# A change to a kernel

A Trainium2 kernel in raw Bass. Each change is traced through the code before it is run; then its result is given, and at the end why.

## The inputs

From the reference program:

~~~python
kernel_name = 'mk_decoder_preln_d1_seqx_r8_b1de40'
~~~

The reference program's inputs, by name, type and shape:

~~~text
x: float32 [4, 256, 256]
ctx_2048: float32 [4, 256, 256]
L0_attn_w_attn: float32 [256, 384]
L0_attn_w_proj: float32 [256, 256]
L0_attn_norm_w: float32 [256]
L0_xattn_q_w: float32 [256, 256]
L0_xattn_q_b: float32 [256]
L0_xattn_k_w: float32 [256, 256]
L0_xattn_k_b: float32 [256]
L0_xattn_v_w: float32 [256, 256]
L0_xattn_v_b: float32 [256]
L0_xattn_k_img_w: float32 [256, 256]
L0_xattn_k_img_b: float32 [256]
L0_xattn_v_img_w: float32 [256, 256]
L0_xattn_v_img_b: float32 [256]
L0_xattn_o_w: float32 [256, 256]
L0_xattn_o_b: float32 [256]
L0_xattn_norm_q_w: float32 [256]
L0_xattn_norm_k_w: float32 [256]
L0_xattn_norm_k_img_w: float32 [256]
L0_ffn_gate_weight: float32 [8, 256]
L0_ffn_gate_up_weights: float32 [8, 352, 256]
L0_ffn_down_weights: float32 [8, 256, 176]
L0_ffn_shared_gate_up: float32 [704, 256]
L0_ffn_shared_down: float32 [256, 352]
~~~

## The kernel

This version passes the check below. Parts that the changes do not touch are left out, as marked.

~~~python
from contextlib import ExitStack
import concourse.bass as bass
from concourse import mybir
ALU = mybir.AluOpType
ACT = mybir.ActivationFunctionType
AX = mybir.AxisListType
F32 = mybir.dt.float32
F32R = mybir.dt.float32r
BF16 = mybir.dt.bfloat16
U32 = mybir.dt.uint32
P = 128
B, S, D = 4, 256, 256
TT = S // P
KC = D // P
NH, HD, NKV = 16, 16, 4
GQ = NH // NKV
QKV = D + 2 * NKV * HD
E, F, FS = 8, 176, 352
FT = E * F + FS
NCH = -(-FT // P)
# ... lines 21 to 27 left out
VW = 32
Q_BIAS, K_BIAS, V_BIAS, O_BIAS, Q_NORM, K_NORM, A_NORM = range(7)
class Signal:
    def __init__(self, sem, per):
        self.sem, self.per = sem, per
    def __call__(self, it, k):
        return self.sem, it * self.per + k
class Ring:
    def __init__(self, banks, ready, uses, wrap=True):
        self.banks, self.ready_sem, self.total = banks, ready, len(uses)
        self.place, last = {}, [None] * len(banks)
        for i, (key, reader) in enumerate(uses):
# ... lines 40 to 42 left out
        for key, reader in uses[:len(banks)]:
            if self.place[key][2] is None and wrap:
                self.place[key][2] = last[self.place[key][1]] + (-1,)
    def bank(self, key):
        return self.banks[self.place[key][1]]
    def ready(self, it, key):
        return self.ready_sem, it * self.total + self.place[key][0] + 1
    def wait_free(self, pe, it, key):
        if self.place[key][2] is None:
            return
        signal, k, *before = self.place[key][2]
        if before:
            if isinstance(it, int) and it == 0:
                return
# ... lines 57 to 70 stand in the diff
    out_v = a["out"].rearrange("b (t p) d -> b p t d", p=P)
    def by_row_chunk(name):
        return a[name].rearrange("(c p) n -> p c n", p=P)
    with ExitStack() as ctx:
        def sb(name, shape, dt=F32):
            return ctx.enter_context(nc.sbuf_tensor(name, shape, dt))
        def sem(name):
            return ctx.enter_context(nc.semaphore(name))
        def sig(name, per):
            return Signal(sem(name), per)
        wqkv = [sb("wqkv_" + s, [P, KC, QKV], F32R) for s in "hl"]
        wp = [sb("wp_" + s, [P, KC, D], F32R) for s in "hl"]
        wq = [sb("wq_" + s, [P, KC, D], F32R) for s in "hl"]
# ... lines 84 to 90 left out
        rows = sb("rows", [P, 7, D])
        rope_c = sb("rope_c", [P, TT, HD])
        rope_s = sb("rope_s", [P, TT, HD])
        ident = sb("ident", [P, P])
# ... lines 95 to 98 left out
        iota_e = sb("iota_e", [P, E])
        neghalf = sb("neghalf", [P, TT])
        eps = sb("eps", [P, 2, TT])
        idle = sb("idle", [P, 1])
        x_in, x1, x2 = (sb(n, [P, TT, D]) for n in ("x_in", "x1", "x2"))
        xn = sb("xn", [P, TT, D])
        xT = [sb("xT_" + s, [P, KC, S], F32R) for s in "hl"]
        fT = [sb("fT_" + s, [P, KC, S], F32R) for s in "hl"]
        ctxT = sb("ctxT", [P, KC, S])
        cT = [sb("cT_" + s, [P, KC, S], F32R) for s in "hl"]
        bn, mv = sb("bn", [P, TT, 6]), sb("mv", [P, TT, 2])
        ve, rstd = sb("ve", [P, TT]), sb("rstd", [P, TT])
        rot, rot2 = (sb(n, [P, TT, (NH + NKV) * HD]) for n in ("rot", "rot2"))
        res = sb("res", [P, TT, D])
# ... lines 113 to 121 left out
        mx = sb("mx", [P, NH, 3])
# ... lines 123 to 130 left out
        cpT = stage[0:3 * E, 0, 2 * S:2 * S + P].bitcast(BF16)
# ... lines 132 to 134 left out
        gt = sb("gt", [P, 6, TT, E])
        gm = sb("gm", [P, 3, TT])
        top, topi, topf = sb("top", [P, TT, 8]), sb("topi", [P, TT, 8], U32), sb("topf", [P, TT, 8])
        cp = sb("cp", [P, TT, 3, E], BF16)
        bank = [ctx.enter_context(nc.psum_tensor(f"bank{i}", [P, 512], F32)) for i in range(8)]
        Y = bank[7]
        w_loaded = [sem("w_loaded0"), sem("w_loaded1")]
        const_loaded, dve_const, pool_const = sem("const_loaded"), sem("dve_const"), sem("pool_const")
# ... lines 143 to 155 stand in the diff
        exp_ready, oT_ready = sig("exp_ready", 2 * NH), sig("oT_ready", 8)
        rden_ready, y_ready, yh_ready, yl_ready = sig("rden_ready", 4), sig("y_ready", 4), sig("yh_ready", 2), sig("yl_ready", 2)
        res_ready, x1_ready, x2_ready = sig("res_ready", 2), sig("x1_ready", 1), sig("x2_ready", 1)
        tanh_ready, fa_ready, fb_ready = (sig(n, NCH) for n in ("tanh_ready", "fa_ready", "fb_ready"))
        fc_ready, cb_ready = sig("fc_ready", NEC), sig("cb_ready", (NEC + 1) // 2)
# ... lines 161 to 174 stand in the diff
                    g_readers[f"{name}{kind}{g}"] = [(signal, k * NH + 4 * g + j + 1) for j in range(4)]
# ... lines 176 to 187 stand in the diff
        FR = Ring([bank[5], bank[6]], sem("f_ready"), f_uses, wrap=False)
# ... lines 189 to 194 left out
        NSMALL = len(pieces)
# ... lines 196 to 199 left out
        for c0 in range(0, NCH - 1, 3):
            c1 = min(c0 + 3, NCH - 1)
# ... lines 202 to 209 stand in the diff
        def staged(n):
# ... lines 211 to 216 left out
        CUT = {"q": (lambda t: heads(rot[:, t, 0:NH * HD]), stack, NH, QPOS),
# ... lines 218 to 222 left out
        def cut_rest(e, engine, which, it):
# ... lines 224 to 227 left out
            for t in range(TT):
                e.wait_ge(*middle_ready[which](it, t + 1))
                engine.tensor_tensor(blocks(which, t)[:, :, lpos], src(t), blocks(which, t)[:, :, mpos][:, :, 0], ALU.subtract)\
# ... lines 231 to 253 stand in the diff
            def load_piece(n):
                if n >= 2:
                    sp.wait_ge(wl_ready, n - 1)
# ... lines 257 to 261 left out
            sp.dma_start(ctxT[:], a["ctxT"][0]).then_inc(ctx_loaded.sem, 16)
            load_piece(1)
            sp.dma_start(rows[:].rearrange("p r d -> p (r d)"), a["rows"].rearrange("r d -> (r d)").partition_broadcast(P)).then_inc(const_loaded, 16)
            for dst, name in ((mask_q, "mask_q"), (mask_k, "mask_k"), (sel_exp, "sel_exp"), (iota_e, "iota_e")):
                sp.dma_start(dst[:], a[name]).then_inc(const_loaded, 16)
            for n in range(2, NPIECE):
                load_piece(n)
# ... lines 269 to 282 stand in the diff
        def _(e):
            A = nc.scalar
            def weight(n):
                e.wait_ge(w_loaded[n % 2], 16 * (n // 2 + 1))
                A.copy(pieces[n][1], staged(n)).then_inc(wh_ready, 1)
# ... lines 288 to 298 stand in the diff
                e.wait_ge(*source_ready)
                for t in range(TT):
                    A.copy(blocks(which, t)[:, :, hpos], src(t).unsqueeze(2).to_broadcast([P, nh, 3, HD])).then_inc(high_ready[which].sem, 1)
                for t in range(TT):
# ... lines 303 to 312 stand in the diff
            def sumsq(st, src, ready):
                r = RMS.index(st)
                def step(it):
                    e.wait_ge(*ready(it))
                    for t in range(TT):
                        ins = A.activation(rot2[:, t, 0:D // 2].bitcast(BF16), src(t), ACT.Square, scale=D ** -0.5, accum_out=ssq[:, r, t:t + 1])
                    ins.then_inc(ssq_ready.sem, 1)
# ... lines 320 to 322 left out
                def step(it, g):
                    for j in range(4):
                        key = (f"{st}{g}", j)
                        n = 4 * g + j + (NH if kind == "x" else 0)
                        e.wait_ge(*T.ready(it, key))
                        groups = max((n - PSLOTS) // 4 + 1, 0)
                        e.wait_ge(O.ready_sem, it * O.total + groups)
                        A.activation(prob[:, n % PSLOTS, 0:width], T.bank(key)[:, 0:width], ACT.Exp, scale=HD ** -0.5)\
                            .then_inc(exp_ready.sem, 1)
                return step
            def place_maxima(k):
                def step(it):
                    e.wait_ge(*nmT_ready(it, k + 1))
                    for r in range(3):
                        e.dma_start(QT[SW + r:SW + r + 1], nmT[r * NH:(r + 1) * NH]).then_inc(nm_placed.sem, 16)
                return step
            def y_high(kind):
                def step(it):
                    key = (kind + "_y", 0)
                    e.wait_ge(*G.ready(it, key))
# ... lines 343 to 349 stand in the diff
                     "self_proj": sumsq("self_proj", lambda t: G.bank(pb)[:, t * D:(t + 1) * D], lambda it: G.ready(it, pb)),
                     "self_nm": place_maxima(0), "x_nm": place_maxima(1), "self_attn": exps("self", S + P), "x_attn": exps("x", 2 * S), "self_y": y_high("self"), "x_y": y_high("x")}
            def ffn(it, n):
                if n < NCH:
                    r = P if CHUNKS[n] < NCH - 1 else FLAST
                    e.wait_ge(*FR.ready(it, ("gu", n)))
# ... lines 356 to 362 stand in the diff
                    j = CHUNKS[n] // 2
                    e.wait_ge(*FR.ready(it, ("cb", j)))
# ... lines 365 to 368 left out
                if 1 <= n <= NCH:
# ... lines 370 to 373 left out
                    if m >= 2:
# ... lines 375 to 381 stand in the diff
            def weight(n):
                e.wait_ge(wh_ready, n + 1)
                L.tensor_tensor(pieces[n][2], staged(n), pieces[n][1], ALU.subtract).then_inc(wl_ready, 1)
            def context_low(it):
                e.wait_ge(*ch_ready(it, 1))
# ... lines 387 to 396 stand in the diff
                def step(it):
                    e.wait_ge(*ssq_ready(it, r + 1))
                    L.tensor_tensor(ms[:, r], ssq[:, r], eps[:, 1], ALU.add).then_inc(ms_ready.sem, 1)
# ... lines 400 to 406 stand in the diff
                    m = n - 1
                    r = P if CHUNKS[m] < NCH - 1 else FLAST
                    e.wait_ge(*ah_ready(it, m + 1))
                    L.tensor_tensor(act_p[1][0:r, m % 2], act[0:r, m % 2], act_p[0][0:r, m % 2], ALU.subtract).then_inc(al_ready.sem, 1)
            L.memset(eps[:, 0], LN_EPS)
            L.memset(eps[:, 1], RMS_EPS)
# ... lines 413 to 426 stand in the diff
                        e.wait_ge(*x_loaded(it, 16))
                    else:
# ... lines 429 to 458 stand in the diff
                    V.tensor_tensor(heads(rot[:, t]), heads(ps[:, 0:n * HD]), rope_c[:, t].unsqueeze(1).to_broadcast([P, n, HD]), ALU.mult)
# ... lines 460 to 466 left out
            def ctx_kv(it):
                for t in range(TT):
                    key = ("ctx_kv", t)
                    e.wait_ge(*G.ready(it, key))
                    ps = G.bank(key)
# ... lines 472 to 477 left out
                def step(it):
                    e.wait_ge(*rms_ready(it, r + 1))
                    for t in range(TT):
                        ins = V.scalar_tensor_tensor(buf[:, t], buf[:, t], rrms[:, r, t:t + 1], rows[:, row], ALU.mult, ALU.mult)
                    ins.then_inc(normed.sem, 1)
                return step
            def evacuate(st, count, dst, ready):
                def step(it):
                    for i in range(count):
                        e.wait_ge(*G.ready(it, (st, i)))
                        out, signal = dst(i)
                        V.tensor_copy(out, G.bank((st, i))[0:SW, :].bitcast(BF16).rearrange("p (h s) -> p h s", s=S)).then_inc(signal.sem, 1)
# ... lines 490 to 506 stand in the diff
                    if kind == "self":
                        V.tensor_copy(nmx[:, 0], mx[:, :, 0])
                        V.tensor_tensor(nmx[:, 1], mx[:, :, 1], mx[:, :, 2], ALU.max).then_inc(nm_step.sem, 1)
# ... lines 510 to 521 left out
                def step(it):
                    key = (kind + "_nm", 0)
                    e.wait_ge(*G.ready(it, key))
                    V.tensor_copy(nmT[:], G.bank(key)[0:3 * NH, 0:S]).then_inc(nmT_ready.sem, 1)
# ... lines 526 to 528 left out
                def step(it, after):
                    for g in ((), (0,), (1,), (2, 3))[after]:
                        e.wait_ge(*O.ready(it, (st, g)))
                        V.tensor_copy(oT[:, g], O.bank((st, g))[:, 0:S]).then_inc(oT_ready.sem, 1)
# ... lines 533 to 547 left out
                def step(it):
                    key = (kind + "_y", 0)
                    e.wait_ge(*yh_ready(it, k + 1))
                    V.tensor_tensor(xT[1][:], two(G.bank(key)[:]), xT[0][:], ALU.subtract).then_inc(yl_ready.sem, 1)
                return step
            def self_proj(it):
# ... lines 554 to 561 left out
                V.tensor_tensor(x1[:], res[:], x_in[:], ALU.add).then_inc(x1_ready.sem, 1)
            def xq(it):
                key = ("xq", 0)
                e.wait_ge(*G.ready(it, key))
                V.tensor_tensor(res[:], two(G.bank(key)[:]), rows[:, Q_BIAS].unsqueeze(1).to_broadcast([P, TT, D]), ALU.add)\
# ... lines 567 to 579 stand in the diff
                     "self_T": evacuate("self_T", 5, lambda i: (QT[0:SW, 4 * i - 4:4 * i], QT_ready) if i else (KT_s[0:SW], KTs_ready), None),
                     "ctx_T": evacuate("ctx_T", 4, lambda i: (KT_x[0:SW, 4 * i:4 * i + 4], KTx_ready), None),
# ... lines 582 to 619 stand in the diff
                    r = P if c < NCH - 1 else FLAST
                    ps = FR.bank(("gu", n))
                    slot = act[0:r, n % 2]
                    if n == 0:
                        e.wait_ge(*FR.ready(it, ("gu", 0)))
                        V.tensor_copy(lgT[FLAST:FLAST + E, :], ps[FLAST:FLAST + E, 0:S]).then_inc(lgT_ready.sem, 1)
                    e.wait_ge(*tanh_ready(it, n + 1))
# ... lines 627 to 641 stand in the diff
            V.memset(QT[SW:P], 0.0)
# ... lines 643 to 646 left out
            e.wait_ge(dve_const, 1)
# ... lines 648 to 654 stand in the diff
                todo = [(c, i, j) for c in chunks for i, j in ((0, 0), (0, 1), (1, 0))]
                for n, (c, i, j) in enumerate(todo):
                    ins = e.matmul(out, lhs[i][0:rows_, c, lcols], rhs[j][0:rows_, c, rcols], start=first and n == 0, stop=n == len(todo) - 1,
                                   skip_group_check=True)
                return ins
            def tile(t):
                return slice(t * P, (t + 1) * P)
# ... lines 662 to 687 stand in the diff
                e.wait_ge(*cl_ready(it, 1))
# ... lines 689 to 692 left out
            def unstack(st, cuts):
                def step(it):
                    i = 0
                    for which in cuts:
                        _, stk, nh, _ = CUT[which]
# ... lines 698 to 721 left out
            def x_max(it, g):
                e.wait_ge(*QT_ready(it, 4 + g + 1))
                e.wait_ge(*KTx_ready(it, g + 1))
                for h in range(4 * g, 4 * g + 4):
# ... lines 726 to 730 left out
                    ins.then_inc(T.ready_sem, 1)
            def attn(kind):
# ... lines 733 to 738 stand in the diff
# ... lines 739 to 785 left out
                def step(it):
                    e.wait_ge(*oT_ready(it, 4 * (k + 1)))
                    for t in range(TT):
                        key = (kind + "_o", t)
                        G.wait_free(e, it, key)
                        for g in range(4):
                            ins = e.transpose(G.bank(key)[:, g * P:(g + 1) * P], oT[:, g, tile(t)], ident[:])
                        ins.then_inc(G.ready_sem, 1)
                return step
            def y_transposed(kind):
                k = 0 if kind == "self" else 1
                def step(it):
                    key = (kind + "_y", 0)
                    G.wait_free(e, it, key)
                    e.wait_ge(*y_ready(it, (k + 1) * TT))
                    for c in range(KC):
                        for t in range(TT):
                            ins = e.transpose(two(G.bank(key)[:])[:, c, tile(t)], xn[:, t, c * P:(c + 1) * P], ident[:])
# ... lines 804 to 817 stand in the diff
                     "self_max": self_max, "x_max": x_max, "self_nm": self_nm, "x_nm": x_nm,
# ... lines 819 to 831 stand in the diff
                    last = c == NCH - 1
                    FR.wait_free(e, it, key)
                    gc, uc = slice(c * P, GW if last else (c + 1) * P), slice(c * P, FT if last else (c + 1) * P)
                    ps = FR.bank(key)
                    product(ps[0:FLAST + E if last else P, 0:S], wg, gc, fT, slice(0, S), range(KC))
                    product(ps[0:FLAST if last else P, S:2 * S], wu, uc, fT, slice(0, S), range(KC)).then_inc(FR.ready_sem, 1)
                if n == 1:
                    e.wait_ge(*lgT_ready(it, 1))
                    FR.wait_free(e, it, ("router", 1))
                    for t in range(TT):
# ... lines 842 to 848 stand in the diff
                        ins = e.transpose(FR.bank(("router", 2))[0:3 * E, 0:P].bitcast(BF16)[:, tile(t)], cp[:, t].rearrange("p r e -> p (r e)"), identb[:])
                    ins.then_inc(FR.ready_sem, 1)
# ... lines 851 to 858 left out
                if n >= LAG:
# ... lines 860 to 864 left out
                    for t in range(TT):
                        for i, (ai, wi) in enumerate(((0, 0), (0, 1), (1, 0))):
                            ins = e.matmul(two(Y[:])[:, t], act_p[ai][0:r, m % 2, tile(t)], wd[wi][0:r, c, :],
# ... lines 868 to 874 stand in the diff
# ... lines 875 to 882 left out
    return {"rope_c": by_tile(np.repeat(cos, 2, axis=1)), "rope_s": by_tile(np.stack([-sin, sin], axis=-1).reshape(S, HD)),
# ... lines 884 to 887 left out
            "iota_e": np.tile(np.arange(E, dtype=np.float32), (P, 1))}
# ... lines 889 to 917 left out
~~~

## The check

Each version is built for the chip and then run in the instruction-level simulator with its race detector on. The run must end, and the outputs must be finite and agree with the reference within bounds. A version can fail by a data race, a semaphore race, a deadlock, NaN or inf, wrong values, a read of memory that it has not written, or a refusal by the build. The simulator fills memory that was never written with NaN and refuses most reads of bytes that still belong to an earlier tile. The race detector takes semaphore waits and drains, with what follows from them, as order. Queue order serves between TensorE's matmuls and transposes, except in the row-tile case below; on another engine it does not order a compute instruction's write after an earlier compute instruction's read, whatever the distance. It also counts as data races, when nothing orders them, two engines on one PSUM bank and 32-partition quadrant, reads included; two matmuls from different row tiles of one tiling mode into one bank and quadrant; and two Pool instructions in which different Q7 cores both read or both write the same 16 partitions, the cores being counted from each operand's start partition. A wait on an engine's compute instruction covers its earlier compute instructions. Most reads of SBUF or PSUM bytes last written under another tensor's name are refused, padding included.

## Change 1, to the kernel above

~~~diff
--- before.py
+++ after.py
@@ -57,14 +57,28 @@
             k -= signal.per
         pe.wait_ge(*signal(it, k))
 LAG = 2
-PLAN = """
-    ctx ln0 F ln0_T F qkv self_split ctx_kv F F self_T ctx_split self_max0 self_max1 F self_max2 self_max3 F
-    self_nm ctx_T F self_attn0 self_attn1 self_attn2 self_attn3 self_o F self_y self_proj ln1 F F ln1_T
-    xq x_split F F x_T x_max0 F x_max1 x_max2 x_max3 x_nm F x_attn0 x_attn1 x_attn2 x_attn3 x_o F x_y F
-    x_proj ln2 ln2_T""".split()
-BODY = [("ffn", PLAN[:i].count("F")) if st == "F" else st for i, st in enumerate(PLAN)]
-assert PLAN.count("F") == NCH + LAG
-ATTN = [st for st in BODY if isinstance(st, str)]
+PLAN = {
+    "tensor": """
+        self_T x_proj- self_max0 ln2_T- self_max1 F self_max2 F self_max3 F self_nm ctx_kv
+        self_attn0 self_attn1 self_attn2 self_attn3 F self_o F self_y self_proj F F ln1_T ctx_T xq F ln0_T+ F x_T
+        x_max0 qkv+ x_max1 F x_max2 x_max3 F x_nm F F x_attn0 x_attn1 F x_attn2 F x_attn3 F x_o x_y""",
+    "vector": """
+        self_T x_proj- ln2s- self_max0 self_max1 ln2n- self_max2 self_max3 ln2_T- self_max4 self_max5 self_max6 self_max7
+        F self_max8 self_max9 self_max10 self_max11 F self_max12 self_max13 self_max14 self_max15 r self_nm F r ctx_kv
+        r r self_attn0 r r r self_attn1 r r r self_attn2 r r r r r self_attn3 F self_o F self_y ctx_split self_proj
+        ln1s F F ln1n ln1_T ctx_T ln0s+ xq F ln0n+ x_split ln0_T+ F x_T
+        x_max0 x_max1 x_max2 x_max3 qkv+ x_max4 x_max5 x_max6 x_max7 F x_max8 x_max9 x_max10 x_max11
+        x_max12 x_max13 x_max14 x_max15 F x_nm F F x_attn0 x_attn1 F x_attn2 F x_attn3 F x_o self_split+ x_y""",
+    "scalar": """
+        ctx_load+ ln2s- ln2_T- F F self_nm F ctx_kv ctx+ self_attn0 self_attn1 self_attn2 self_attn3 F self_y F self_proj
+        ln1s F ctx_split F ln1_T x_load+ ln0s+ xq F x_split ln0_T+ F F F x_nm F F x_attn0 x_attn1 F x_attn2 F x_attn3 F
+        self_split+ x_y"""}
+PLAN = {engine: plan.split() for engine, plan in PLAN.items()}
+PLAN["gpsimd"] = PLAN["scalar"]
+NR = 15
+assert all(plan.count("F") == NCH + LAG for plan in PLAN.values()) and PLAN["vector"].count("r") == NR
+HEAD = ["ln0s", "ln0n", "ctx", "ln0_T", "qkv", "self_split"]
+ATTN = [st for st in PLAN["tensor"] if st[-1] not in "F+-"]
 CHUNKS = [NCH - 1] + list(range(NEC, NCH - 1)) + list(range(NEC))
 def build(nc, a):
     x_v = a["x"].rearrange("b (t p) d -> b p t d", p=P)
@@ -143,13 +157,13 @@
         wh_ready, wl_ready = sem("wh_ready"), sem("wl_ready")
         x_loaded, ctx_loaded = sig("x_loaded", 16), sig("ctx_loaded", 16)
         ch_ready, cl_ready = sig("ch_ready", 1), sig("cl_ready", 1)
-        ln_stats, ln_mv, ln_ve, ln_rstd = (sig(n, 3) for n in ("ln_stats", "ln_mv", "ln_ve", "ln_rstd"))
-        xn_ready, xh_ready, xl_ready = (sig(n, 3) for n in ("xn_ready", "xh_ready", "xl_ready"))
+        ln_stats, ln_mv, ln_ve, ln_rstd, xn_ready, xh_ready, xl_ready = (
+            [sig(f"ln{k}_{n}", 1) for k in range(3)] for n in ("stats", "mv", "ve", "rstd", "xn_ready", "high_ready", "low_ready"))
         rope_parts, rot_ready, v_self, v_ctx = sig("rope_parts", TT), sig("rot_ready", TT), sig("v_self", TT), sig("v_ctx", TT)
         high_ready, rest_ready, middle_ready, low_ready = ({w: sig(f"{w}_{n}_ready", TT) for w in ("q", "k", "ck", "xq")}
                                                            for n in ("high", "rest", "middle", "low"))
         QT_ready, KTs_ready, KTx_ready = sig("QT_ready", 8), sig("KTs_ready", 1), sig("KTx_ready", 4)
-        RMS = [st for st in ATTN if st in ("ctx_kv", "self_proj", "xq")]
+        RMS = ["ctx_kv", "self_proj", "xq"]
         raw_ready, normed = sig("raw_ready", 2), sig("normed", 2)
         ssq_ready, ms_ready, rms_ready = (sig(n, 3) for n in ("ssq_ready", "ms_ready", "rms_ready"))
         head_max, nm_step, nmp_ready, nmT_ready, nm_placed = sig("head_max", 2 * NH), sig("nm_step", 8), sig("nmp_ready", 2), sig("nmT_ready", 2), sig("nm_placed", 96)
@@ -161,14 +175,13 @@
         ah_ready, al_ready, down_done = (sig(n, NCH) for n in ("ah_ready", "al_ready", "down_done"))
         lgT_ready, gate_step, gate_exp = sig("lgT_ready", 1), sig("gate_step", 14), sig("gate_exp", 1)
         cp_ready, cpT_ready, x3_ready, out_done = sig("cp_ready", 1), sig("cpT_ready", 1), sig("x3_ready", 1), sig("out_done", 16)
-        g_readers = {"ln0_T": [(xl_ready, 1)], "ln1_T": [(xl_ready, 2)], "ln2_T": [(xl_ready, 3)],
-                     "qkv": [(v_self, t + 1) for t in range(TT)], "ctx_kv": [(v_ctx, t + 1) for t in range(TT)],
+        g_readers = {"ln1_T": [(xl_ready[1], 1)], "ctx_kv": [(v_ctx, t + 1) for t in range(TT)],
                      "self_T": [(KTs_ready, 1)] + [(QT_ready, i + 1) for i in range(4)],
                      "ctx_T": [(KTx_ready, i + 1) for i in range(4)], "x_T": [(QT_ready, i + 5) for i in range(4)],
                      "self_nm": [(nmT_ready, 1)], "x_nm": [(nmT_ready, 2)],
                      "self_o": [(y_ready, 1), (y_ready, 2)], "x_o": [(y_ready, 3), (y_ready, 4)],
                      "self_y": [(yl_ready, 1)], "x_y": [(yl_ready, 2)],
-                     "self_proj": [(res_ready, 1)], "xq": [(raw_ready, 2)], "x_proj": [(res_ready, 2)]}
+                     "self_proj": [(res_ready, 1)], "xq": [(raw_ready, 2)]}
         for kind, signal in (("_max", head_max), ("_attn", exp_ready)):
             for k, name in enumerate(("self", "x")):
                 for g in range(4):
@@ -176,12 +189,15 @@
         G = T = Ring(bank[0:4], sem("g_ready"), [((st, i), r) for st in ATTN for i, r in enumerate(g_readers.get(st, ()))])
         O = Ring([bank[4]], sem("pv_ready"),
                  [((st, g), (oT_ready, 4 * k + g + 1)) for k, st in enumerate(("self_attn", "x_attn")) for g in range(4)])
+        H = Ring([bank[4]], sem("head_ready"), [(("ln0_T", 0), (xl_ready[0], 1)), (("qkv", 0), (v_self, 1)), (("qkv", 1), (v_self, 2))],
+                 wrap=False)
+        R = Ring([bank[4]], sem("tail_ready"), [(("x_proj", 0), (res_ready, 2)), (("ln2_T", 0), (xl_ready[2], 1))], wrap=False)
         f_uses = []
         for n, c in enumerate(CHUNKS):
             f_uses.append((("gu", n), (fb_ready, n + 1)))
             if n == 1:
                 f_uses.append((("router", 1), (gate_step, 2)))
-            if n == 2:
+            if n == 3:
                 f_uses.append((("router", 2), (cpT_ready, 1)))
             if c < NEC and c % 2 == 0:
                 f_uses.append((("cb", c // 2), (cb_ready, c // 2 + 1)))
@@ -202,8 +218,8 @@
             pieces.append((a["wd"][c0 * P:c1 * P, :].rearrange("(c p) n -> p c n", p=P), wd[0][:, c0:c1], wd[1][:, c0:c1]))
         pieces.append((a["wd"][(NCH - 1) * P:FT, :].unsqueeze(1), wd[0][0:FLAST, NCH - 1:NCH], wd[1][0:FLAST, NCH - 1:NCH]))
         NPIECE = len(pieces)
-        W_AFTER = {"ctx": range(1, 3), "ctx_kv": range(3, NSMALL)}
-        late = ["ctx_split", "self_max3", "self_o", "self_proj", "ln1", "x_split", "x_T", "x_max3", "x_o"]
+        W_AFTER = {"ln0_T": range(1, 3), "self_split": range(3, NSMALL)}
+        late = ["ctx_kv", "self_attn3", "self_y", "self_proj", "ctx_split", "x_split", "x_nm", "x_attn3", "x_y"]
         per = -(-(NPIECE - NSMALL) // len(late))
         for i, st in enumerate(late):
             W_AFTER[st] = range(min(NSMALL + i * per, NPIECE), min(NSMALL + (i + 1) * per, NPIECE))
@@ -231,23 +247,41 @@
                     .then_inc(low_ready[which].sem, 1)
         def two(ap):
             return ap.rearrange("p (c n) -> p c n", c=2)
-        def run(e, it, steps, ffn_steps, attn=True, ffn=True, after=None):
-            for st in BODY:
-                if isinstance(st, tuple):
+        def first(it):
+            return isinstance(it, int) and it == 0
+        def run(plan, it, steps, ffn_steps, attn=True, ffn=True, head=True, after=None):
+            for i, st in enumerate(plan):
+                name = st.rstrip("0123456789+-")
+                if name == "F":
                     if ffn and ffn_steps:
-                        ffn_steps(it - 1, st[1])
+                        ffn_steps(it - 1, plan[:i].count("F"))
+                elif name == "r":
+                    if ffn:
+                        steps["router"](it - 1, plan[:i].count("r"))
+                elif st[-1] == "-":
+                    if ffn and name in steps:
+                        steps[name](it - 1)
+                elif st[-1] == "+":
+                    if attn and head and name in steps:
+                        steps[name](it + 1)
                 elif attn:
                     if st in steps:
                         steps[st](it)
-                    elif st[:-1] in steps:
-                        steps[st[:-1]](it, int(st[-1]))
+                    elif name in steps:
+                        steps[name](it, int(st[len(name):]))
                     if after:
                         after(st)
-        def program(e, steps, ffn_steps, after=None):
-            run(e, 0, steps, ffn_steps, ffn=False, after=after)
-            with e.Fori(1, B) as it:
-                run(e, it, steps, ffn_steps)
-            run(e, B, steps, ffn_steps, attn=False)
+        def program(e, plan, steps, ffn_steps, after=None):
+            for st in HEAD:
+                if st in steps:
+                    steps[st](0)
+                if after:
+                    after(st)
+            run(plan, 0, steps, ffn_steps, ffn=False, after=after)
+            with e.Fori(1, B - 1) as it:
+                run(plan, it, steps, ffn_steps)
+            run(plan, B - 1, steps, ffn_steps, head=False)
+            run(plan, B, steps, ffn_steps, attn=False)
         block = ctx.enter_context(nc.Block())
         @block.sync
         def _(sp):
@@ -269,14 +303,8 @@
             def store(it):
                 sp.wait_ge(*x3_ready(it, 1))
                 sp.dma_start(out_v[it], x2[:]).then_inc(out_done.sem, 16)
-            with sp.Fori(1, B) as it:
-                sp.wait_ge(*x1_ready(it, 0))
-                sp.dma_start(x_in[:], x_v[it]).then_inc(x_loaded.sem, 16)
-                sp.wait_ge(*cl_ready(it, 0))
-                sp.wait_ge(*ch_ready(it, 0))
-                sp.dma_start(ctxT[:], a["ctxT"][it]).then_inc(ctx_loaded.sem, 16)
-                store(it - 1)
-            store(B - 1)
+            with sp.Fori(0, B) as it:
+                store(it)
             sp.wait_ge(*out_done(B, 0))
         NCONST = 9
         @block.scalar
@@ -288,11 +316,19 @@
             def context_high(it):
                 e.wait_ge(*ctx_loaded(it, 16))
                 A.copy(cT[0][:], ctxT[:]).then_inc(ch_ready.sem, 1)
+            def x_load(it):
+                e.wait_ge(*x1_ready(it - 1, 1))
+                e.dma_start(x_in[:], x_v[it]).then_inc(x_loaded.sem, 16)
+            def ctx_load(it):
+                e.wait_ge(*cl_ready(it - 1, 1))
+                e.wait_ge(*ch_ready(it - 1, 1))
+                e.dma_start(ctxT[:], a["ctxT"][it]).then_inc(ctx_loaded.sem, 16)
             def ln(k):
-                def step(it):
-                    e.wait_ge(*G.ready(it, (f"ln{k}_T", 0)))
+                ring = (H, G, R)[k]
+                def step(it):
+                    e.wait_ge(*ring.ready(it, (f"ln{k}_T", 0)))
                     dst = fT[0] if k == 2 else xT[0]
-                    A.copy(dst[:], two(G.bank((f"ln{k}_T", 0))[:])).then_inc(xh_ready.sem, 1)
+                    A.copy(dst[:], two(ring.bank((f"ln{k}_T", 0))[:])).then_inc(xh_ready[k].sem, 1)
                 return step
             def cut(which, it, source_ready):
                 src, _, nh, (hpos, mpos, _) = CUT[which]
@@ -303,10 +339,12 @@
                     e.wait_ge(*rest_ready[which](it, t + 1))
                     A.copy(blocks(which, t)[:, :, mpos], src(t).unsqueeze(2).to_broadcast([P, nh, 2, HD])).then_inc(middle_ready[which].sem, 1)
             def self_split(it):
+                if not first(it):
+                    e.wait_ge(*G.ready(it - 1, ("x_o", 1)))
                 cut("q", it, rot_ready(it, TT))
                 cut("k", it, rot_ready(it, TT))
             def ctx_split(it):
-                e.wait_ge(*G.ready(it, ("self_T", 4)))
+                e.wait_ge(*G.ready(it, ("self_o", 1)))
                 cut("ck", it, normed(it, 1))
             def x_split(it):
                 cut("xq", it, normed(it, 2))
@@ -343,7 +381,7 @@
                     A.copy(xT[0][:], two(G.bank(key)[:])).then_inc(yh_ready.sem, 1)
                 return step
             pb = ("self_proj", 0)
-            steps = {"ctx": context_high, "ln0_T": ln(0), "ln1_T": ln(1), "ln2_T": ln(2), "self_split": self_split,
+            steps = {"x_load": x_load, "ctx_load": ctx_load, "ctx": context_high, "ln0_T": ln(0), "ln1_T": ln(1), "ln2_T": ln(2), "self_split": self_split,
                      "ctx_split": ctx_split, "x_split": x_split,
                      "ctx_kv": sumsq("ctx_kv", lambda t: kn[:, t], lambda it: raw_ready(it, 1)),
                      "xq": sumsq("xq", lambda t: res[:, t], lambda it: raw_ready(it, 2)),
@@ -356,7 +394,7 @@
                     if n >= 2:
                         e.wait_ge(*al_ready(it, n - 1))
                     A.activation(act[0:r, n % 2], FR.bank(("gu", n))[0:r, 0:S], ACT.Tanh, scale=0.5).then_inc(tanh_ready.sem, 1)
-                if n == 1:
+                if n == 2:
                     e.wait_ge(*gate_step(it, 2))
                     A.activation(gt[:, 1], gt[:, 0], ACT.Exp).then_inc(gate_exp.sem, 1)
                 if n < NCH and CHUNKS[n] < NEC and CHUNKS[n] % 2 == 0:
@@ -375,7 +413,7 @@
                         e.wait_ge(*down_done(it, m - 1))
                     A.copy(act_p[0][0:r, m % 2], act[0:r, m % 2]).then_inc(ah_ready.sem, 1)
             weight(0)
-            program(e, steps, ffn, lambda st: [weight(n) for n in W_AFTER.get(st, ())])
+            program(e, PLAN["scalar"], steps, ffn, lambda st: [weight(n) for n in W_AFTER.get(st, ())])
         @block.gpsimd
         def _(e):
             L = nc.gpsimd
@@ -387,10 +425,10 @@
                 L.tensor_tensor(cT[1][:], ctxT[:], cT[0][:], ALU.subtract).then_inc(cl_ready.sem, 1)
             def ln(k):
                 def step(it):
-                    e.wait_ge(*ln_mv(it, k + 1))
-                    L.tensor_tensor(ve[:], mv[:, :, 1], eps[:, 0], ALU.add).then_inc(ln_ve.sem, 1)
-                    e.wait_ge(*ln_ve(it, k + 1))
-                    L.tensor_tensor(rstd[:], ve[:], neghalf[:], ALU.pow).then_inc(ln_rstd.sem, 1)
+                    e.wait_ge(*ln_mv[k](it, 1))
+                    L.tensor_tensor(ve[:], mv[:, :, 1], eps[:, 0], ALU.add).then_inc(ln_ve[k].sem, 1)
+                    e.wait_ge(*ln_ve[k](it, 1))
+                    L.tensor_tensor(rstd[:], ve[:], neghalf[:], ALU.pow).then_inc(ln_rstd[k].sem, 1)
                 return step
             def rms(st):
                 r = RMS.index(st)
@@ -400,7 +438,7 @@
                     e.wait_ge(*ms_ready(it, r + 1))
                     L.tensor_tensor(rrms[:, r], ms[:, r], neghalf[:], ALU.pow).then_inc(rms_ready.sem, 1)
                 return step
-            steps = {"ctx": context_low, "ln0": ln(0), "ln1": ln(1), "ln2": ln(2),
+            steps = {"ctx": context_low, "ln0s": ln(0), "ln1s": ln(1), "ln2s": ln(2),
                      "self_split": lambda it: cut_rest(e, L, "k", it), "ctx_split": lambda it: cut_rest(e, L, "ck", it), "ctx_kv": rms("ctx_kv"), "self_proj": rms("self_proj"), "xq": rms("xq")}
             def ffn(it, n):
                 if 1 <= n <= NCH:
@@ -413,14 +451,14 @@
             L.memset(neghalf[:], -0.5).then_inc(pool_const, 1)
             e.wait_ge(pool_const, 1)
             weight(0)
-            program(e, steps, ffn, lambda st: [weight(n) for n in W_AFTER.get(st, ())])
+            program(e, PLAN["gpsimd"], steps, ffn, lambda st: [weight(n) for n in W_AFTER.get(st, ())])
         @block.vector
         def _(e):
             V = nc.vector
             def carry(signal, count):
                 e.wait_ge(signal, count)
                 V.memset(idle[:], 0.0)
-            def ln(k):
+            def ln_stats_of(k):
                 src = (x_in, x1, x2)[k]
                 def step(it):
                     if k == 0:
@@ -429,30 +467,35 @@
                         e.wait_ge(*(x1_ready, x2_ready)[k - 1](it, 1))
                     for t in range(TT):
                         ins = V.bn_stats(bn[:, t], src[:, t])
-                    ins.then_inc(ln_stats.sem, 1)
-                    carry(*ln_stats(it, k + 1))
+                    ins.then_inc(ln_stats[k].sem, 1)
+                    carry(*ln_stats[k](it, 1))
                     for t in range(TT):
                         ins = V.bn_aggr(mv[:, t], bn[:, t])
-                    ins.then_inc(ln_mv.sem, 1)
-                    e.wait_ge(*ln_rstd(it, k + 1))
+                    ins.then_inc(ln_mv[k].sem, 1)
+                return step
+            def ln(k):
+                src = (x_in, x1, x2)[k]
+                def step(it):
+                    e.wait_ge(*ln_rstd[k](it, 1))
                     for t in range(TT):
                         ins = V.tensor_scalar(xn[:, t], src[:, t], mv[:, t, 0:1], rstd[:, t:t + 1], ALU.subtract, ALU.mult)
-                    ins.then_inc(xn_ready.sem, 1)
+                    ins.then_inc(xn_ready[k].sem, 1)
                 return step
             def ln_low(k):
+                ring = (H, G, R)[k]
                 def step(it):
                     key = (f"ln{k}_T", 0)
-                    e.wait_ge(*xh_ready(it, k + 1))
+                    e.wait_ge(*xh_ready[k](it, 1))
                     hl = fT if k == 2 else xT
-                    V.tensor_tensor(hl[1][:], two(G.bank(key)[:]), hl[0][:], ALU.subtract).then_inc(xl_ready.sem, 1)
+                    V.tensor_tensor(hl[1][:], two(ring.bank(key)[:]), hl[0][:], ALU.subtract).then_inc(xl_ready[k].sem, 1)
                 return step
             def qkv(it):
                 pair = lambda ap, n: ap.rearrange("p (h c j) -> p h c j", c=HD // 2, j=2)
                 n = NH + NKV
                 for t in range(TT):
                     key = ("qkv", t)
-                    e.wait_ge(*G.ready(it, key))
-                    ps = G.bank(key)
+                    e.wait_ge(*H.ready(it, key))
+                    ps = H.bank(key)
                     qk = pair(ps[:, 0:n * HD], n)
                     cs = rope_c[:, t].rearrange("p (c j) -> p c j", j=2)
                     sn = rope_s[:, t].rearrange("p (c j) -> p c j", j=2)
@@ -490,17 +533,16 @@
                 return step
             def row_max(kind):
                 st = kind + "_max"
-                def step(it, g):
-                    for h in range(4 * g, 4 * g + 4):
-                        key = (f"{st}{g}", h % 4)
-                        e.wait_ge(*T.ready(it, key))
-                        ps = T.bank(key)
-                        if kind == "self":
-                            ins = V.tensor_reduce(mx[:, h], ps[:, 0:3 * P].rearrange("p (b k) -> p b k", k=P), AX.X, ALU.max)
-                        else:
-                            ins = V.tensor_reduce(mx[:, h, 0:TT], two(ps[:]), AX.X, ALU.max)
-                        ins.then_inc(head_max.sem, 1)
-                    if g < 3:
+                def step(it, h):
+                    key = (f"{st}{h // 4}", h % 4)
+                    e.wait_ge(*T.ready(it, key))
+                    ps = T.bank(key)
+                    if kind == "self":
+                        ins = V.tensor_reduce(mx[:, h], ps[:, 0:3 * P].rearrange("p (b k) -> p b k", k=P), AX.X, ALU.max)
+                    else:
+                        ins = V.tensor_reduce(mx[:, h, 0:TT], two(ps[:]), AX.X, ALU.max)
+                    ins.then_inc(head_max.sem, 1)
+                    if h < NH - 1:
                         return
                     k = 0 if kind == "self" else 1
                     e.wait_ge(*head_max(it, (k + 1) * NH))
@@ -567,13 +609,13 @@
                     .then_inc(raw_ready.sem, 1)
             def x_proj(it):
                 key = ("x_proj", 0)
-                e.wait_ge(*G.ready(it, key))
-                V.tensor_tensor(res[:], two(G.bank(key)[:]), rows[:, O_BIAS].unsqueeze(1).to_broadcast([P, TT, D]), ALU.add)\
+                e.wait_ge(*R.ready(it, key))
+                V.tensor_tensor(res[:], two(R.bank(key)[:]), rows[:, O_BIAS].unsqueeze(1).to_broadcast([P, TT, D]), ALU.add)\
                     .then_inc(res_ready.sem, 1)
                 e.wait_ge(*res_ready(it, 2))
-                e.wait_ge(*out_done(it, 0)) if not isinstance(it, int) else None
                 V.tensor_tensor(x2[:], res[:], x1[:], ALU.add).then_inc(x2_ready.sem, 1)
-            steps = {"ln0": ln(0), "ln1": ln(1), "ln2": ln(2), "ln0_T": ln_low(0), "ln1_T": ln_low(1), "ln2_T": ln_low(2),
+            steps = {"ln0s": ln_stats_of(0), "ln1s": ln_stats_of(1), "ln2s": ln_stats_of(2), "ln0n": ln(0), "ln1n": ln(1), "ln2n": ln(2),
+                     "ln0_T": ln_low(0), "ln1_T": ln_low(1), "ln2_T": ln_low(2),
                      "self_nm": nm_out("self"), "x_nm": nm_out("x"), "self_y": y_low("self"), "x_y": y_low("x"),
                      "qkv": qkv, "ctx_kv": ctx_kv, "ctx_split": norm("ctx_kv", kn, K_NORM), "self_split": lambda it: cut_rest(e, V, "q", it),
                      "x_split": lambda it: (norm("xq", res, Q_NORM)(it), cut_rest(e, V, "xq", it)),
@@ -582,38 +624,52 @@
                      "x_T": evacuate("x_T", 4, lambda i: (QT[0:SW, 4 * i:4 * i + 4], QT_ready), None),
                      "self_max": row_max("self"), "x_max": row_max("x"), "self_attn": attn("self"), "x_attn": attn("x"),
                      "self_o": out_tokens("self"), "x_o": out_tokens("x"), "self_proj": self_proj, "xq": xq, "x_proj": x_proj}
-            def router(it):
+            def router(it, k):
                 lg = FR.bank(("router", 1))[:, 0:TT * E].rearrange("p (t e) -> p t e", e=E)
                 wide = lambda ap: ap.unsqueeze(2).to_broadcast([P, TT, E])
-                k = [0]
-                def after(ins):
-                    ins.then_inc(gate_step.sem, 1)
-                    k[0] += 1
-                    carry(*gate_step(it, k[0]))
-                e.wait_ge(*FR.ready(it, ("router", 1)))
-                after(V.tensor_reduce(gm[:, 0], lg, AX.X, ALU.max))
-                after(V.tensor_tensor(gt[:, 0], lg, wide(gm[:, 0]), ALU.subtract))
-                e.wait_ge(*gate_exp(it, 1))
-                after(V.tensor_reduce(gm[:, 1], gt[:, 1], AX.X, ALU.add))
-                after(V.reciprocal(gm[:, 2], gm[:, 1]))
-                after(V.tensor_tensor(gt[:, 2], gt[:, 1], wide(gm[:, 2]), ALU.mult))
-                for t in range(TT):
-                    ins = V.max(top[:, t], gt[:, 2, t])
-                after(ins)
-                for t in range(TT):
-                    ins = V.max_index(topi[:, t], top[:, t], gt[:, 2, t])
-                after(ins)
-                after(V.tensor_copy(topf[:], topi[:]))
-                for j in range(2):
-                    ins = V.tensor_tensor(gt[:, 3 + j], iota_e[:].unsqueeze(1).to_broadcast([P, TT, E]),
-                                          topf[:, :, j:j + 1].to_broadcast([P, TT, E]), ALU.is_equal)
-                after(ins)
-                after(V.tensor_tensor(gt[:, 3], gt[:, 3], gt[:, 4], ALU.add))
-                after(V.tensor_tensor(gt[:, 5], gt[:, 3], gt[:, 2], ALU.mult))
-                after(V.tensor_copy(cp[:, :, 0], gt[:, 5]))
-                after(V.tensor_tensor(gt[:, 4], gt[:, 5], cp[:, :, 0], ALU.subtract))
-                after(V.tensor_copy(cp[:, :, 1], gt[:, 4]))
-                V.tensor_tensor(cp[:, :, 2], gt[:, 4], cp[:, :, 1], ALU.subtract).then_inc(cp_ready.sem, 1)
+                if k == 0:
+                    e.wait_ge(*FR.ready(it, ("router", 1)))
+                elif k in (5, 6):
+                    carry(*gate_step(it, k))
+                else:
+                    e.wait_ge(*gate_step(it, k))
+                if k == 0:
+                    ins = V.tensor_reduce(gm[:, 0], lg, AX.X, ALU.max)
+                elif k == 1:
+                    ins = V.tensor_tensor(gt[:, 0], lg, wide(gm[:, 0]), ALU.subtract)
+                elif k == 2:
+                    e.wait_ge(*gate_exp(it, 1))
+                    ins = V.tensor_reduce(gm[:, 1], gt[:, 1], AX.X, ALU.add)
+                elif k == 3:
+                    ins = V.reciprocal(gm[:, 2], gm[:, 1])
+                elif k == 4:
+                    ins = V.tensor_tensor(gt[:, 2], gt[:, 1], wide(gm[:, 2]), ALU.mult)
+                elif k == 5:
+                    for t in range(TT):
+                        ins = V.max(top[:, t], gt[:, 2, t])
+                elif k == 6:
+                    for t in range(TT):
+                        ins = V.max_index(topi[:, t], top[:, t], gt[:, 2, t])
+                elif k == 7:
+                    ins = V.tensor_copy(topf[:], topi[:])
+                elif k == 8:
+                    for j in range(2):
+                        ins = V.tensor_tensor(gt[:, 3 + j], iota_e[:].unsqueeze(1).to_broadcast([P, TT, E]),
+                                              topf[:, :, j:j + 1].to_broadcast([P, TT, E]), ALU.is_equal)
+                elif k == 9:
+                    ins = V.tensor_tensor(gt[:, 3], gt[:, 3], gt[:, 4], ALU.add)
+                elif k == 10:
+                    ins = V.tensor_tensor(gt[:, 5], gt[:, 3], gt[:, 2], ALU.mult)
+                elif k == 11:
+                    ins = V.tensor_copy(cp[:, :, 0], gt[:, 5])
+                elif k == 12:
+                    ins = V.tensor_tensor(gt[:, 4], gt[:, 5], cp[:, :, 0], ALU.subtract)
+                elif k == 13:
+                    ins = V.tensor_copy(cp[:, :, 1], gt[:, 4])
+                else:
+                    ins = V.tensor_tensor(cp[:, :, 2], gt[:, 4], cp[:, :, 1], ALU.subtract)
+                ins.then_inc(gate_step.sem if k < NR - 1 else cp_ready.sem, 1)
+            steps["router"] = router
             def ffn(it, n):
                 if n < NCH:
                     c = CHUNKS[n]
@@ -627,15 +683,13 @@
                     V.scalar_tensor_tensor(slot, slot, 1.0, ps[0:r, 0:S], ALU.add, ALU.mult).then_inc(fa_ready.sem, 1)
                     e.wait_ge(*fa_ready(it, n + 1))
                     V.scalar_tensor_tensor(slot, slot, 0.5, ps[0:r, S:2 * S], ALU.mult, ALU.mult).then_inc(fb_ready.sem, 1)
+                    if n == 3:
+                        e.wait_ge(*FR.ready(it, ("router", 2)))
+                        V.tensor_copy(cpT, FR.bank(("router", 2))[0:3 * E, 0:P].bitcast(BF16)).then_inc(cpT_ready.sem, 1)
                     if c < NEC:
                         e.wait_ge(*cb_ready(it, c // 2 + 1))
                         e.wait_ge(*fb_ready(it, n + 1))
                         V.tensor_tensor(slot, slot, cb[:, c // 2 % 2, c % 2 * S:(c % 2 + 1) * S], ALU.mult).then_inc(fc_ready.sem, 1)
-                if n == 1:
-                    router(it)
-                if n == 2:
-                    e.wait_ge(*FR.ready(it, ("router", 2)))
-                    V.tensor_copy(cpT, FR.bank(("router", 2))[0:3 * E, 0:P].bitcast(BF16)).then_inc(cpT_ready.sem, 1)
                 if n == NCH + LAG - 1:
                     e.wait_ge(*down_done(it, NCH))
                     V.tensor_tensor(x2[:], two(Y[:]), x2[:], ALU.add).then_inc(x3_ready.sem, 1)
@@ -648,7 +702,7 @@
             V.memset(V_s[:, :, :, HD:HD + 1], 1.0)
             V.memset(V_x[:, :, :, HD:HD + 1], 1.0).then_inc(dve_const, 1)
             e.wait_ge(const_loaded, 16 * NCONST)
-            program(e, steps, ffn)
+            program(e, PLAN["vector"], steps, ffn)
         @block.tensor
         def _(e):
             def product(out, lhs, lcols, rhs, rcols, chunks, first=True, rows_=P):
@@ -662,26 +716,32 @@
             def weights(it, n):
                 if isinstance(it, int) and it == 0:
                     e.wait_ge(wl_ready, n)
+            def values_bank_free(it):
+                if not first(it):
+                    e.wait_ge(*oT_ready(it - 1, 4))
             def ln(k):
+                ring = (H, G, R)[k]
                 def step(it):
                     key = (f"ln{k}_T", 0)
-                    e.wait_ge(*xn_ready(it, k + 1))
+                    e.wait_ge(*xn_ready[k](it, 1))
+                    if k == 0:
+                        values_bank_free(it)
                     if k == 0 and isinstance(it, int) and it == 0:
                         e.wait_ge(const_loaded, 16 * NCONST)
-                    G.wait_free(e, it, key)
+                    ring.wait_free(e, it, key)
                     for c in range(KC):
                         for t in range(TT):
-                            ins = e.transpose(two(G.bank(key)[:])[:, c, tile(t)], xn[:, t, c * P:(c + 1) * P], ident[:])
-                    ins.then_inc(G.ready_sem, 1)
+                            ins = e.transpose(two(ring.bank(key)[:])[:, c, tile(t)], xn[:, t, c * P:(c + 1) * P], ident[:])
+                    ins.then_inc(ring.ready_sem, 1)
                 return step
             def qkv(it):
                 weights(it, 1)
-                e.wait_ge(*xh_ready(it, 1))
-                e.wait_ge(*xl_ready(it, 1))
+                e.wait_ge(*xh_ready[0](it, 1))
+                e.wait_ge(*xl_ready[0](it, 1))
                 for t in range(TT):
                     key = ("qkv", t)
-                    G.wait_free(e, it, key)
-                    product(G.bank(key)[:, 0:QKV], xT, tile(t), wqkv, slice(0, QKV), range(KC)).then_inc(G.ready_sem, 1)
+                    H.wait_free(e, it, key)
+                    product(H.bank(key)[:, 0:QKV], xT, tile(t), wqkv, slice(0, QKV), range(KC)).then_inc(H.ready_sem, 1)
             def ctx_kv(it):
                 weights(it, 3)
                 e.wait_ge(*ch_ready(it, 1))
@@ -733,6 +793,10 @@
                 st = kind + "_attn"
                 k = 0 if kind == "self" else 1
                 def values(it, g):
+                    if kind == "self" and g == 0 and not first(it):
+                        e.wait_ge(*xl_ready[2](it - 1, 1))
+                    if kind == "x" and g == 0 and not (isinstance(it, int) and it == B - 1):
+                        e.wait_ge(*v_self(it + 1, TT))
                     O.wait_free(e, it, (st, g))
                     out = O.bank((st, g))
                     for kt in range(TT):
@@ -804,14 +868,18 @@
                     ins.then_inc(G.ready_sem, 1)
                 return step
             def project(st, lhs, rhs, n, waits):
-                def step(it):
+                ring = R if st == "x_proj" else G
+                def step(it):
+                    if st == "x_proj":
+                        e.wait_ge(wl_ready, n)
+                        e.wait_ge(*oT_ready(it, 8))
                     weights(it, n)
                     for w, k in waits:
                         e.wait_ge(*w(it, k))
-                    G.wait_free(e, it, (st, 0))
-                    for t in range(TT):
-                        ins = product(two(G.bank((st, 0))[:])[:, t], lhs, tile(t), rhs, slice(0, D), range(KC))
-                    ins.then_inc(G.ready_sem, 1)
+                    ring.wait_free(e, it, (st, 0))
+                    for t in range(TT):
+                        ins = product(two(ring.bank((st, 0))[:])[:, t], lhs, tile(t), rhs, slice(0, D), range(KC))
+                    ins.then_inc(ring.ready_sem, 1)
                 return step
             (self_nm, self_attn), (x_nm, x_attn) = attn("self"), attn("x")
             steps = {"ln0_T": ln(0), "ln1_T": ln(1), "ln2_T": ln(2), "qkv": qkv, "ctx_kv": ctx_kv, "self_T": unstack("self_T", ("k", "q")), "ctx_T": unstack("ctx_T", ("ck",)), "x_T": unstack("x_T", ("xq",)),
@@ -819,13 +887,13 @@
                      "self_attn": self_attn, "x_attn": x_attn, "self_o": to_tokens("self"), "x_o": to_tokens("x"),
                      "self_y": y_transposed("self"), "x_y": y_transposed("x"),
                      "self_proj": project("self_proj", xT, wp, 4, [(yh_ready, 1), (yl_ready, 1)]),
-                     "xq": project("xq", xT, wq, 5, [(xh_ready, 2), (xl_ready, 2)]),
+                     "xq": project("xq", xT, wq, 5, [(xh_ready[1], 1), (xl_ready[1], 1)]),
                      "x_proj": project("x_proj", xT, wo, 6, [(yh_ready, 2), (yl_ready, 2)])}
             def ffn(it, n):
                 if n == 0:
                     e.wait_ge(wl_ready, NPIECE)
-                    e.wait_ge(*xh_ready(it, 3))
-                    e.wait_ge(*xl_ready(it, 3))
+                    e.wait_ge(*xh_ready[2](it, 1))
+                    e.wait_ge(*xl_ready[2](it, 1))
                 if n < NCH:
                     c = CHUNKS[n]
                     key = ("gu", n)
@@ -842,7 +910,7 @@
                         ins = e.matmul(FR.bank(("router", 1))[:, t * E:(t + 1) * E], lgT[FLAST:FLAST + E, tile(t)],
                                        ident[FLAST:FLAST + E, FLAST:FLAST + E], start=True, stop=True, skip_group_check=True)
                     ins.then_inc(FR.ready_sem, 1)
-                if n == 2:
+                if n == 3:
                     e.wait_ge(*cp_ready(it, 1))
                     FR.wait_free(e, it, ("router", 2))
                     for t in range(TT):
@@ -868,7 +936,7 @@
                                            start=m == 0 and t == 0 and i == 0, stop=m == NCH - 1 and i == 2, skip_group_check=True)
                     ins.then_inc(down_done.sem, 1)
             e.wait_ge(dve_const, 2)
-            program(e, steps, ffn)
+            program(e, PLAN["tensor"], steps, ffn)
 _OUT = ((B, S, D), "float32")
 def _constants(np):
     p = np.arange(P)
~~~

### Trace

Step 1. The hunks, in order.
- PLAN becomes one list per engine. Suffix `-` means batch it-1, `+` means it+1, `r` is one router slice, and HEAD is new.
- LN signals split into three sets with per 1. RMS order is fixed.
- g_readers loses ln0_T, ln2_T, qkv and x_proj. Rings H and R are added on bank[4], beside O. `("router", 2)` moves from n 2 to n 3.
- W_AFTER and `late` get new keys. `run` and `program` are rewritten with Fori(1, B - 1) and two tail runs.
- SP keeps only the stores. x_in and ctxT loads move to the scalar queue.
- Scalar: ln uses the rings, self_split waits for x_o, ctx_split waits for self_o, the router Exp moves to n == 2.
- Vector: ln is split into stats and normalise, row_max goes per head, x_proj reads R and loses the out_done wait, router is sliced, the cpT copy moves to n 3.
- Tensor: values_bank_free and new waits in values and project.

Step 2. Do the plans line up in F and r? NCH is ceil(1760/128) = 14, so each plan needs 16 F. The assert checks that. The vector r groups are 1, 1, 2, 3, 3, 5, which is 15 = NR. Slices 0 to 13 increment gate_step, 14 of them, equal to its per; slice 14 increments cp_ready. The counts hold.

Step 3. Can the router deadlock? CHUNKS starts 13, 11, 12, 0. Vector order is F0, F1, r0, self_nm, F2, r1, then r2 and on. Tensor router 1 needs lgT_ready from vector F0. Scalar F2 issues tanh for n = 2 first, then waits `gate_step(it, 2)`. Vector F2 needs only that tanh, and r1 then gives value 2. Slice 2 waits gate_exp, which scalar has now produced. Tensor F3 needs cp_ready, and all 15 slices precede vector F3. No cycle here.

Step 4. FR slots alternate: gu0 on bank 5, gu1 on 6, router1 on 5, gu2 on 6, gu3 on 5, router2 on 6, cb0 on 5. Tensor at n = 3 issues gu3, then router2. cb0 waits for fb_ready 4, which vector sets before its router2 copy. gu4 on bank 6 waits cpT_ready, set at vector n 3. The use order matches the ring order.

Step 5. Do the router slices keep data order? Slice k waits `gate_step(it, k)`, the completion of slice k-1, which covers earlier vector instructions; slices 5 and 6 also have the carry memset. Slice 14 waits for 14. Each read of gt, gm, top or cp thus has its producer complete.

Step 6. Bank 4 has three rings. Batch it+1's ln0_T waits `oT_ready(it, 4)`, so self_attn's four reads have ended. qkv follows with v_self waits inside H. x_attn g = 0 waits `v_self(it + 1, TT)`, skipped at it == B-1, where no head step ran. x_proj waits `oT_ready(it, 8)`. ln2_T waits res_ready 2 through R. self_attn of the next batch waits `xl_ready[2](it - 1, 1)`. Reader and writer engines are separated at each handover.

Step 7. Does qkv+ deadlock between x_max0 and x_max1? Tensor emits the four heads of x_max0, then qkv t = 0, then waits v_self 1 for t = 1. Vector runs x_max0..3, exactly those four heads, then qkv+, which frees the bank. In bank 4 nothing else is pending. It moves on.

Step 8. Moved loads. `x_load(it+1)` waits `x1_ready(it, 1)`, after vector's last read of x_in. `ctx_load(it+1)` waits cl_ready and ch_ready of it, both readers of ctxT. The readers wait x_loaded and ctx_loaded at 16. Batch 0 loads both from SP and its completion precedes the next, since those waits depend on it. Ordered.

Step 9. LN scratch. ln2 and ln0 share bn, mv, ve, rstd and xn. Each ln normalise waits ln_rstd, and its low step waits scalar's xh_ready, which waits the transpose. The next stats (ln0s+ after ln1_T, ln2s- after x_y) stand behind these. xT for ln0_T+ is written only after `H.ready`, and the tensor ran xq before it; x_y's write waits for transposes issued after qkv. x_proj of it-1 reads xT before the next self_y transpose. These close.

Step 10. x2. Who touches it? Vector x_proj writes `V.tensor_tensor(x2[:], res[:], x1[:], ALU.add)`. Vector F 15 writes x2 and increments x3_ready. SP then runs `sp.wait_ge(*x3_ready(it, 1))` and `sp.dma_start(out_v[it], x2[:]).then_inc(out_done.sem, 16)`, which reads x2. The question is what holds the next batch's x_proj behind that read. The diff removes `e.wait_ge(*out_done(it, 0)) if not isinstance(it, int) else None`.

Step 11. By hand. Trip it = 1: x_proj(0) writes x2 with no store pending; vector F15 after x_attn3 sets x3_ready to 1; SP issues store(0). Vector goes on with x_o, self_split+ and x_y. Trip it = 2: self_T, then x_proj(1). Its waits are `R.ready(1, ("x_proj", 0))` and `res_ready(1, 2)`. R.ready rests on tensor's wl_ready, `oT_ready(1, 8)`, yh_ready and yl_ready. None of these comes from SP. The new write of x2 can be issued while the DMA read of store(0) is open.

Step 12. Is there an indirect path? The only printed out_done wait is `sp.wait_ge(*out_done(B, 0))`, at SP's end, and SP increments nothing else in its store loop. x3_ready orders the read after the earlier write, not the later write after the read. The Trainium skill's DMA page says that DMA completion is known only from the full semaphore increment. Left-out lines of self_proj, attn and out_tokens cannot be read; the printed removal shows no replacement. The time between F15 and x_proj (x_o, x_y and self_T) may well outlast the transfer, but elapsed time is not order for the detector. The same pair recurs with it = 3 and with the final run: x_proj(3) against store(2).

Step 13. Remaining places. The `late` names all occur in the scalar plan without suffix, so `after` reaches them in trip 0. HEAD covers ln0_T and self_split. For gpsimd, unknown names such as x_load are skipped because `name in steps` is tested. No operand changes memory kind illegally: PSUM reads stay on vector and scalar.

Step 14. The rest of the pipeline closes: semaphore counts, bank 4 handovers and the router slices. The x2 write against the still-open store read is unordered on every schedule from trip it = 2. Values would probably stay right, as the DMA likely ends in time, so the forecast is a data race reported on x2 between SP's DMA read and the vector add. The remaining doubt is a wait hidden in unseen lines.

Verdict before the run: it fails with a data race (chance of passing: 14 in 100).

### Result

The version failed with a data race.

~~~text
RaceCondition: Single-core race (core 0)
WRITE(x2) without proper synchronization with prior op READ(x2) that updates out_done to 16, but this WRITE only waited on out_done >= 0. The prior op is SDMA packets on HWDGE queue of SP (qSPDynamicHW) engines 0,1,2,3,4,5,6,7,8,9,10,11,12,13,14,15 (#31 on engine 0).
Prior Instruction I-113 :  SP DMACopy out=[dt.float32@out_0_set:R[SP_tmp_111][[256, 128], [32768, 2], [1, 256]], R64[SP_bcreg1_lo:SP_bcreg1_hi]] in=[dt.float32@x2_set:[[512, 128], [256, 2], [1, 256]], R64[SP_bcreg1_lo:SP_bcreg1_hi]] queue=qSPDynamicHW mode=Copy oob_is_err=True cce_op=AluOpType.bypass single_packet=False ant_dge_precooked=True  update:S[out_done]+=16
Current Instruction I-1778 : DVE TensorTensor wait:S[res_ready]>=R[DVE_tmp_1775] out=[dt.float32@x2_set:[[512, 128], [1, 512]]] in=[dt.float32@res_set:[[512, 128], [1, 512]], dt.float32@x1_set:[[512, 128], [1, 512]]] op=AluOpType.add  update:S[x2_ready]++1
~~~

## Trying a fix

Steps 10 to 12 found this fault. `READ(x2)`, I-113, is the SP store that raises `out_done` to 16; I-1778 is vector `x_proj`, whose write waited only for `out_done >= 0`. The repair restores that wait, now also for integer batches.

~~~diff
--- before.py
+++ after.py
@@ -614,4 +614,5 @@
                     .then_inc(res_ready.sem, 1)
                 e.wait_ge(*res_ready(it, 2))
+                e.wait_ge(*out_done(it, 0))
                 V.tensor_tensor(x2[:], res[:], x1[:], ALU.add).then_inc(x2_ready.sem, 1)
             steps = {"ln0s": ln_stats_of(0), "ln1s": ln_stats_of(1), "ln2s": ln_stats_of(2), "ln0n": ln(0), "ln1n": ln(1), "ln2n": ln(2),
~~~

`out_done(it, 0)` is 16 * it: 0 for batch 0, then 16, 32 and 48, so every earlier store has landed before x2 is overwritten. The store of batch it - 1 needs only an `x3_ready` that vector F 15 raised before, so no cycle arises, and the next increment follows this wait. The first report may have hidden a race in a later trip or in the two tail runs, mostly over scratch in left-out lines. Chance of passing: 82 in 100.

The patched version passed the check.

The run confirms that the unconditional `e.wait_ge(*out_done(it, 0))` orders the add behind the stores of all earlier batches, and that no further race was hidden; the patched version was not run on a chip. This cures the fault. It gives up only the overlap of that add, and of the vector work queued behind it, with a store still in flight. The sliced router, bank 4 rings and moved loads stay.

## Why change 1 failed

The deciding rule is from the Trainium skill's DMA page: a DMA has finished only at its full semaphore increment. Before the change, `x_proj` waited for that in its loop, and batch 0, the one integer batch, had no earlier store. After it, `x_proj` runs for batches 0 and 1 in the loop and for batches 2 and 3 with an integer `it`, so the old condition would have skipped the wait for batches 2 and 3. A chip has the same missing order, so a slow store could send out overwritten x2; that harm was not run.

The trace in hindsight. Steps 10 to 12 decided it: the deleted wait, and no other path from SP. Three statements are too wide, all harmless. Step 5 says "Slice k waits `gate_step(it, k)`"; slice 0 waits `FR.ready(it, ("router", 1))` instead. Step 8 says the readers wait `x_loaded` and `ctx_loaded` at 16; the Pool reader `context_low` waits `ch_ready(it, 1)`, which the scalar copy raises after its own `ctx_loaded` wait. Step 1 says SP keeps only the stores; SP also keeps the weight, constant and batch 0 loads, and only its loop is reduced to stores. The recounts of 16 F, 15 r and the FR banks hold. Step 12's doubt about left-out lines is settled by the message. The patched version keeps the bank 4 rings, the sliced router and the moved loads, so the simulator accepts those closures; this says nothing about a chip.

To carry over. When a software-pipelining change moves a step to another batch and deletes a wait on a store's completion, check that the next compute write of the stored buffer is still ordered after the full DMA increment, by its own wait or by one that it follows; the semaphore that started the store does not order that write.
